# A change to a kernel

A Trainium2 kernel in Tile for eight cores. Each change is traced through the code before it is run; then its result is given, and at the end why.

## The inputs

From the reference program:

~~~python
kernel_name = 'mk_decoder_postln_d1_seqx_r4_f4fd8a'
~~~

The reference program's inputs, by name, type and shape, before any split over the cores:

~~~text
x: bfloat16 [4, 512, 512]
fside_BxS2xS2_0: bfloat16 [4, 512, 512]
ctx_1024: bfloat16 [4, 512, 256]
L0_attn_Wqkv: bfloat16 [512, 1536]
L0_attn_bqkv: bfloat16 [1536]
L0_attn_Wo: bfloat16 [512, 512]
L0_attn_bo: bfloat16 [512]
L0_ffn_gate_w: bfloat16 [16, 512]
L0_ffn_expert_bias: bfloat16 [16]
L0_ffn_w1: bfloat16 [16, 512, 352]
L0_ffn_w2: bfloat16 [16, 352, 512]
L0_ffn_w3: bfloat16 [16, 512, 352]
L0_ffn_sw1: bfloat16 [512, 704]
L0_ffn_sw2: bfloat16 [704, 512]
L0_ffn_sw3: bfloat16 [512, 704]
~~~

## The kernel

This version passes the check below.

~~~python
import numpy as np
import concourse.bass as bass
from concourse import mybir
from concourse.dve_ops import TENSOR_MUL_SAT
from concourse.masks import make_identity
BF = mybir.dt.bfloat16
F32 = mybir.dt.float32
F16 = mybir.dt.float16
OP = mybir.AluOpType
AF = mybir.ActivationFunctionType
AX = mybir.AxisListType
MAGIC = 1536.0
EPS_Q = 1e-6
FMAX = 3.4028234e38
GROUPS = [list(range(8))]
def input_shard_spec():
    b = ("core_a", "core_b")
    return {"x": (b, None, None), "fside_BxS2xS2_0": (b, None, None), "ctx_1024": (b, None, None)}
class K:
    def __init__(self, tc, ins, outs):
        self.tc, self.nc, self.ins, self.out = tc, tc.nc, ins, outs[0]
        self.n = 0
    def ps(self, shape, dt=F32, tag="ps", bufs=None):
        self.n += 1
        kw = {} if bufs is None else {"bufs": bufs}
        return self.psum.tile(shape, dt, tag=tag, name=f"ps{self.n}", **kw)
    def t(self, shape, dt, name, bufs=None, tag=None):
        self.n += 1
        kw = {} if bufs is None else {"bufs": bufs}
        return self.pool.tile(shape, dt, name=f"{name}_{self.n}", tag=tag or f"{name}_{self.n}", **kw)
    def copy(self, out, in_, eng):
        if eng == "v":
            self.nc.vector.tensor_copy(out, in_)
        else:
            self.nc.scalar.activation(out, in_, AF.Copy)
    def ag(self, o, i):
        tc = self.tc
        with tc.collective(replica_groups=GROUPS, shared_outs=[o], sems=1) as cc:
            (recv,) = cc.sems
            inc = cc.remote_dma_broadcast_einops(o, i, remote_sem=recv, repeat="R p f -> S p R f")
            cc.wait_inc(recv, 16, acquire=[o])
def kernel(tc, ins, outs):
    nc = tc.nc
    k = K(tc, ins, outs)
    V, S, G, T = nc.vector, nc.scalar, nc.gpsimd, nc.tensor
    out = outs[0]
    import ml_dtypes
    pp = np.arange(128)[:, None]
    ii = np.arange(128)[None, :]
    hm01 = np.zeros((2, 128, 2, 128), np.float32)
    hmneg = np.zeros((2, 128, 2, 128), np.float32)
    for h in range(2):
        own, oth = pp <= ii, pp <= ii + h - 1
        hm01[h] = np.stack([own, oth], 1)
        hmneg[h] = np.where(np.stack([own.T, oth.T], 1), 0.0, -30000.0)
    hm = np.stack([hm01, hmneg], 1).astype(ml_dtypes.bfloat16)
    mask_d = nc.inline_tensor(hm, name="cmask")
    cst_b = np.concatenate([np.broadcast_to(np.arange(256)[None], (128, 256)), (pp < ii)], 1)
    cstb_d = nc.inline_tensor(cst_b.astype(ml_dtypes.bfloat16), name="cstb")
    cst_f = np.concatenate([pp + 128 * np.arange(8)[None], np.broadcast_to(-2.4e-7 * np.arange(16)[None], (128, 16))], 1)
    cstf_d = nc.inline_tensor(cst_f.astype(np.float32), name="cstf")
    pid = nc.sync.partition_id()
    par = pid % 2
    order = tc.manual_schedule(engines={mybir.EngineType.PE, mybir.EngineType.SP})
    with order, tc.sbuf_pool(name="sb", bufs=1) as pool:
        k.pool = pool
        psA = tc.psum_pool(name="psA", bufs=2)
        k.psum = psA.__enter__()
        ps2 = lambda shape, dt=F32: k.ps(shape, dt, "s2", 3)
        t, ps = k.t, k.ps
        xk = t([128, 4, 512], BF, "xk", tag="xk")
        xv = ins["x"].rearrange("b (t p two) d -> (b two) p t d", two=2, p=128)
        nc.sync.dma_start(out=xk[:, 0:2, :], in_=xv[bass.ds(par, 1)].rearrange("o p t d -> p (o t) d"))
        nc.sync.dma_start(out=xk[:, 2:4, :], in_=xv[bass.ds(1 - par, 1)].rearrange("o p t d -> p (o t) d"))
        xo = xk[:, 0:2, :]
        wqkv = t([128, 4, 1536], BF, "wqkv", tag="T16")
        wq_v = ins["L0_attn_Wqkv"][:].rearrange("(c p) n -> p c n", p=128)
        for c in range(3):
            nc.sync.dma_start(out=wqkv[:, :, 512 * c : 512 * c + 512], in_=wq_v[:, :, 512 * c : 512 * c + 512])
        b12 = t([12, 128], BF, "b12")
        nc.scalar.dma_start(out=b12[:], in_=ins["L0_attn_bqkv"][:].rearrange("(c p) -> c p", p=128))
        bv = t([1, 512], BF, "bv")
        nc.scalar.dma_start(out=bv[:], in_=ins["L0_attn_bqkv"][1024:1536].rearrange("(o n) -> o n", o=1))
        bo = t([1, 512], BF, "bo")
        nc.scalar.dma_start(out=bo[:], in_=ins["L0_attn_bo"][:].rearrange("(o n) -> o n", o=1))
        mask = t([128, 2, 2, 128], BF, "mask")
        nc.sync.dma_start(out=mask[:], in_=mask_d[bass.ds(par, 1)].rearrange("o m p a n -> p (o m) a n"))
        wo = t([128, 4, 512], BF, "wo", tag="T4d")
        nc.sync.dma_start(out=wo[:], in_=ins["L0_attn_Wo"][:].rearrange("(c p) n -> p c n", p=128))
        w1q = t([128, 4, 512], BF, "w1q", tag="w1q")
        nc.sync.dma_start(out=w1q[:], in_=ins["fside_BxS2xS2_0"][0].rearrange("(c p) n -> p c n", p=128))
        w2q = t([128, 4, 256], BF, "w2q")
        nc.sync.dma_start(out=w2q[:], in_=ins["ctx_1024"][0].rearrange("(c p) n -> p c n", p=128))
        pair0 = nc.vector.partition_id() // 2 * 2
        gw = t([16, 512], BF, "gw")
        nc.scalar.dma_start(out=gw[:], in_=ins["L0_ffn_gate_w"][:])
        cstb = t([128, 384], BF, "cstb")
        nc.scalar.dma_start(out=cstb[:], in_=cstb_d[:])
        cstf = t([128, 24], F32, "cstf")
        nc.scalar.dma_start(out=cstf[:], in_=cstf_d[:])
        iota, triu, slotid = cstb[:, 0:256], cstb[:, 256:384], cstf[:, 0:8]
        eb = t([1, 16], BF, "eb")
        nc.scalar.dma_start(out=eb[:], in_=ins["L0_ffn_expert_bias"][:].rearrange("(o n) -> o n", o=1))
        SW1 = t([128, 4, 704], BF, "SW1")
        SW3 = t([128, 4, 704], BF, "SW3")
        SW2 = t([128, 6, 512], BF, "SW2")
        nc.sync.dma_start(out=SW1[:], in_=ins["L0_ffn_sw1"][:].rearrange("(c p) n -> p c n", p=128))
        nc.sync.dma_start(out=SW3[:], in_=ins["L0_ffn_sw3"][:].rearrange("(c p) n -> p c n", p=128))
        nc.sync.dma_start(out=SW2[:, 0:5, :], in_=ins["L0_ffn_sw2"][0:640, :].rearrange("(c p) n -> p c n", p=128))
        nc.sync.dma_start(out=SW2[0:64, 5, :], in_=ins["L0_ffn_sw2"][640:704, :])
        W1, W3 = {}, {}
        W2 = t([128, 8, 3, 512], BF, "W2", tag="W2")
        G.memset(W2[0:32, :, 2, :], 0.0)
        def load_w13(e, gate=None):
            W1[e] = t([128, 4, 352], BF, "W1", bufs=12, tag="W1")
            W3[e] = t([128, 4, 352], BF, "W3", bufs=12, tag="W3")
            if gate is not None:
                V.tensor_copy(W1[e][0:1, 0, 0:1], gate)
            nc.sync.dma_start(out=W1[e][:], in_=ins["L0_ffn_w1"][e].rearrange("(c p) i -> p c i", p=128))
            nc.sync.dma_start(out=W3[e][:], in_=ins["L0_ffn_w3"][e].rearrange("(c p) i -> p c i", p=128))
        def load_w2(e):
            nc.sync.dma_start(out=W2[:, e % 8, 0:2, :], in_=ins["L0_ffn_w2"][e][0:256, :].rearrange("(c p) d -> p c d", p=128))
            nc.sync.dma_start(out=W2[32:128, e % 8, 2, :], in_=ins["L0_ffn_w2"][e][256:352, :])
        def load_group(g, gate=None):
            for e in range(4 * g, 4 * g + 4):
                load_w13(e, gate if e == 4 * g else None)
                if g < 2:
                    load_w2(e)
        load_group(0)
        idb = t([128, 128], BF, "idb")
        make_identity(nc, idb[:])
        idf = t([128, 128], F32, "idf")
        make_identity(nc, idf[:])
        idh = t([128, 128], F16, "idh")
        make_identity(nc, idh[:])
        onesr = t([1, 128], BF, "onesr")
        V.memset(onesr[:], 1.0)
        onesf = t([128, 128], F32, "onesf")
        V.memset(onesf[:], 1.0)
        onesb = t([128, 128], BF, "onesb")
        G.memset(onesb[:], 1.0)
        zer = t([128, 128], BF, "zer")
        G.memset(zer[:], 0.0)
        epsln = t([128, 1], F32, "epsln")
        V.memset(epsln[:], 1e-5)
        dmy = t([1, 8], F32, "dmy")
        def act_table(i, func, after):
            S.activation(dmy[0:1, i : i + 1], after, func, scale=0.0)
        magic = t([128, 1], F32, "magic")
        V.memset(magic[:], MAGIC)
        wz = t([128, 512], BF, "wz", tag="wr")
        V.memset(wz[:], 0.0)
        def warm(n, rhs=None, lhsT=None, bank=None):
            if n == 0:
                return
            rhs = wz[:] if rhs is None else rhs
            p_ = k.ps([128, 512], F32, "wm", 1) if bank is None else bank
            for _ in range(n):
                T.matmul(p_[:, 0 : rhs.free_size()], lhsT=idb[:] if lhsT is None else lhsT, rhs=rhs, start=True, stop=True)
        warm(9, lhsT=wz[:, 0:128], bank=ps([128, 512]))
        bT = t([128, 12], F32, "bT")
        p_ = ps([128, 12], BF)
        T.transpose(p_[:], b12[:], idb[0:12, 0:12])
        V.tensor_copy(bT[:], p_[:])
        xT = t([128, 4, 512], BF, "xT", tag="T4b")
        for jj in range(2):
            for c2 in range(2):
                p_ = ps([128, 2, 2, 128], BF)
                for ci in range(2):
                    for j in range(2):
                        c = 2 * c2 + ci
                        T.transpose(p_[:, ci, j, :], xk[:, 2 * jj + j, 128 * c : 128 * c + 128], idb[:])
                k.copy(xT[:, 2 * c2 : 2 * c2 + 2, 256 * jj : 256 * jj + 256], p_[:].rearrange("p c j n -> p c (j n)"), "v" if c2 else "s")
        qT = t([128, 4, 256], BF, "qT", tag="hq0")
        kT = t([128, 4, 512], BF, "kT", tag="T4c")
        va = t([128, 4, 16, 33], BF, "va", tag="T7")
        V.memset(va[:, :, :, 32:33], 1.0)
        sc_q = 1.0 / float(np.sqrt(32.0))
        def qk_proj(c):
            p_ = ps([128, 256])
            for d in range(4):
                T.matmul(p_[:], lhsT=wqkv[:, d, 128 * c : 128 * c + 128], rhs=xT[:, d, 0:256], start=d == 0, stop=d == 3)
            V.tensor_scalar(qT[:, c, :], p_[:], bT[:, c : c + 1], sc_q, OP.add, OP.mult)
            p_ = ps([128, 512])
            for d in range(4):
                T.matmul(p_[:], lhsT=wqkv[:, d, 512 + 128 * c : 512 + 128 * c + 128], rhs=xT[:, d, :], start=d == 0, stop=d == 3)
            if c % 2:
                V.tensor_scalar(kT[:, c, :], p_[:], bT[:, 4 + c : 5 + c], None, OP.add)
            else:
                S.activation(kT[:, c, :], p_[:], AF.Identity, bias=bT[:, 4 + c : 5 + c])
        def v_proj(j):
            p_ = ps([128, 512])
            for d in range(4):
                T.matmul(p_[:], lhsT=xT[:, d, 128 * j : 128 * j + 128], rhs=wqkv[:, d, 1024:1536], start=d == 0, stop=False)
            T.matmul(p_[:], lhsT=onesr[:], rhs=bv[:], start=False, stop=True)
            V.tensor_copy(va[:, j, :, 0:32], p_[:].rearrange("p (h n) -> p h n", h=16))
        ao = t([128, 2, 16, 32], BF, "ao", tag="ao")
        rl = t([128, 2, 16], F32, "rl")
        m01 = mask[:, 0]
        pts = {}
        def scores(c, cc):
            for rp in range(2):
                s_ = ps2([128, 2, 512])
                for ri in range(2):
                    r = 32 * (2 * rp + ri)
                    for a in range(2):
                        T.matmul(s_[:, ri, 256 * a : 256 * a + 256], lhsT=kT[r : r + 32, c, 256 * a : 256 * a + 128], rhs=qT[r : r + 32, c, :], start=True, stop=True)
                pt = t([128, 2, 2, 2, 128], BF, "pt1", bufs=3 if c == 2 else 4, tag="y" if c == 2 else "pt1")
                S.activation(pt[:].rearrange("p r a b n -> p r (a b n)"), s_[:], AF.Exp)
                V.tensor_tensor(pt[:, :, :, 0, :], pt[:, :, :, 0, :], m01.unsqueeze(1).to_broadcast([128, 2, 2, 128]), OP.mult)
                pts[(c, rp)] = pt
        def late(cp):
            for rp in range(2):
                s_ = ps2([128, 2, 2, 2, 128])
                for ri in range(2):
                    r = 32 * (2 * rp + ri)
                    for ci in range(2):
                        for a in range(2):
                            c = 2 * cp + ci
                            T.matmul(s_[:, ri, ci, a, :], lhsT=kT[r : r + 32, c, 256 * a + 128 : 256 * a + 256], rhs=qT[r : r + 32, c, 128:256], start=True, stop=True)
                pt = t([128, 2, 2, 2, 128], BF, "pt2", bufs=3, tag="pt2")
                S.activation(pt[:].rearrange("p r c a n -> p (r c a n)"), s_[:].rearrange("p r c a n -> p (r c a n)"), AF.Exp)
                v = pt[:].rearrange("p r c a n -> p (r c) a n")
                V.tensor_tensor(v, v, m01.unsqueeze(1).to_broadcast([128, 4, 2, 128]), OP.mult)
                pts[("l", cp, rp)] = pt
        def av(cp, fill=0):
            for tt in range(2):
                if fill:
                    warm(fill, bank=ps([128, 512]))
                o_ = ps([128, 8, 33])
                for hh in range(8):
                    ci, rr = hh // 4, hh % 4
                    h = 8 * cp + hh
                    p1, p2 = pts[(2 * cp + ci, rr // 2)], pts[("l", cp, rr // 2)]
                    blocks = [(p1[:, rr % 2, a, tt, :], va[:, 2 * a, h, :]) for a in range(2)]
                    if tt:
                        blocks += [(p2[:, rr % 2, ci, a, :], va[:, 2 * a + 1, h, :]) for a in range(2)]
                    for i, (l_, r_) in enumerate(blocks):
                        T.matmul(o_[:, hh, :], lhsT=l_, rhs=r_, start=i == 0, stop=i == len(blocks) - 1)
                rv_ = rl[:, tt, 8 * cp : 8 * cp + 8]
                V.reciprocal(rv_, o_[:, :, 32])
                V.tensor_tensor(ao[:, tt, 8 * cp : 8 * cp + 8, :], o_[:, :, 0:32], rv_.unsqueeze(2).to_broadcast([128, 8, 32]), OP.mult)
        qk_proj(0)
        qk_proj(1)
        scores(0, 0)
        scores(1, 0)
        v_proj(0)
        v_proj(2)
        late(0)
        v_proj(1)
        v_proj(3)
        qk_proj(2)
        scores(2, 1)
        qk_proj(3)
        scores(3, 1)
        av(0)
        wmx = [t([128, 512], BF, "wmxa", tag="xqT"), t([128, 256], BF, "wmxb")]
        wab = t([128, 4, 512], BF, "wab", tag="T4b")
        U16 = mybir.dt.uint16
        for i, (w_, n) in enumerate(((w1q, 512), (w2q, 256))):
            V.tensor_scalar(wab[:, :, 0:n].bitcast(U16), w_[:].bitcast(U16), 0x7FFF, None, OP.bitwise_and)
            V.tensor_tensor(wab[:, 0:2, 0:n], wab[:, 0:2, 0:n], wab[:, 2:4, 0:n], OP.max)
            V.tensor_tensor(wmx[i][:], wab[:, 0, 0:n], wab[:, 1, 0:n], OP.max)
        late(1)
        aoT = t([128, 4, 256], BF, "aoT", tag="aoT")
        def ao_flip(c2):
            p_ = ps([128, 2, 2, 128], BF)
            for ci in range(2):
                for j in range(2):
                    T.transpose(p_[:, ci, j, :], ao[:, j].rearrange("p h n -> p (h n)")[:, 128 * (2 * c2 + ci) : 128 * (2 * c2 + ci) + 128], idb[:])
            k.copy(aoT[:, 2 * c2 : 2 * c2 + 2, :], p_[:].rearrange("p c j n -> p c (j n)"), "v")
        ao_flip(0)
        av(1, 3)
        warm(3, bank=ps([128, 512]))
        def attention_true_max():
            for tt in range(2):
                nj = 2 * (tt + 1)
                for h in range(16):
                    c, r = h // 4, 32 * (h % 4)
                    s_ = ps([128, nj, 128])
                    n = 0
                    for jb in range(tt + 1):
                        for a in range(2):
                            T.matmul(s_[:, n, :], lhsT=qT[r : r + 32, c, 128 * tt : 128 * tt + 128], rhs=kT[r : r + 32, c, 256 * a + 128 * jb : 256 * a + 128 * jb + 128], start=True, stop=True)
                            n += 1
                    sm = t([128, 4, 128], F32, "sm", bufs=4, tag="pt1")
                    if tt:
                        V.tensor_copy(sm[:, 0:2, :], s_[:, 0:2, :])
                    V.tensor_tensor(sm[:, nj - 2 : nj, :], s_[:, nj - 2 : nj, :], mask[:, 1], OP.add)
                    nm = t([128, 1], F32, "nm", bufs=2, tag="nm")
                    V.tensor_reduce(nm[:], sm[:, 0:nj, :], AX.XY, OP.max, negate=True)
                    pe = t([128, 4, 128], BF, "pe", bufs=4, tag="pt1")
                    S.activation(pe[:, 0:nj, :], sm[:, 0:nj, :], AF.Exp, bias=nm[:])
                    pt_ = ps([128, 4, 128], BF)
                    for j in range(nj):
                        T.transpose(pt_[:, j, :], pe[:, j, :], idb[:])
                    pt = t([128, 4, 128], BF, "ptf", bufs=3, tag="pt2")
                    V.tensor_copy(pt[:, 0:nj, :], pt_[:, 0:nj, :])
                    o_ = ps([128, 33])
                    for j in range(nj):
                        T.matmul(o_[:], lhsT=pt[:, j, :], rhs=va[:, 2 * (j % 2) + j // 2, h, :], start=j == 0, stop=j == nj - 1)
                    rs = t([128, 1], F32, "rs", bufs=2, tag="rs")
                    V.reciprocal(rs[:], o_[:, 32:33])
                    V.tensor_scalar(ao[:, tt, h, :], o_[:, 0:32], rs[:], None, OP.mult)
        psA.__exit__(None, None, None)
        psB = tc.psum_pool(name="psB", bufs=7)
        k.psum = psB.__enter__()
        flag = t([1, 1], mybir.dt.int32, "flag")
        act_table(0, AF.Sqrt, pts[("l", 1, 1)][0:1, 0, 0, 0, 0:1])
        def layernorm(src, dst, tagn):
            for i in range(2):
                st = t([128, 6], F32, "lnst", bufs=2, tag="lnst")
                mv = t([128, 2], F32, "lnmv", bufs=2, tag="lnmv")
                sd = t([128, 1], F32, "lnsd", bufs=2, tag="lnsd")
                rstd = t([128, 1], F32, "lnr", bufs=2, tag="lnr")
                V.bn_stats(st[:], src[i])
                V.bn_aggr(mv[:], st[:])
                S.activation(sd[:], mv[:, 1:2], AF.Sqrt, bias=epsln[:])
                V.reciprocal(rstd[:], sd[:])
                if i == 0:
                    nmr = t([128, 1], F32, "lnm", bufs=2, tag="lnm")
                    V.scalar_tensor_tensor(nmr[:], mv[:, 0:1], -1.0, rstd[:], OP.mult, OP.mult)
                    S.activation(dst[i], src[i], AF.Identity, bias=nmr[:], scale=rstd[:])
                else:
                    V.tensor_scalar(dst[i], src[i], mv[:, 0:1], rstd[:], OP.subtract, OP.mult)
        def amax_tok(src, nch, dst, cols):
            for i in range(2):
                p_ = ps([128, nch, 128])
                for c in range(nch):
                    T.transpose(p_[:, c, :], src[i][:, 128 * c : 128 * c + 128], idf[:])
                V.tensor_reduce(cols[:, i, :], p_[:], AX.X, OP.max, apply_absolute_value=True)
            V.tensor_tensor(dst, cols[:, 0, :], cols[:, 1, :], OP.max)
        cols1 = t([128, 2, 4], F32, "cols1")
        x1 = t([128, 2, 512], F32, "x1", tag="x1")
        send1 = t([128, 4], F32, "send1")
        def post_attn(mid=lambda: None):
            pp_ = [ps([128, 512]) for _ in range(2)]
            st = t([128, 2, 6], F32, "pst", bufs=2, tag="pst")
            mv = t([128, 2, 2], F32, "pmv", bufs=2, tag="pmv")
            sd = t([128, 2, 2], F32, "psd", bufs=2, tag="psd")
            nmr = t([128, 1], F32, "lnm", bufs=2, tag="lnm")
            for tt in range(2):
                T.matmul(pp_[tt][:], lhsT=idb[:], rhs=xo[:, tt, :], start=True, stop=False)
                T.matmul(pp_[tt][:], lhsT=onesr[:], rhs=bo[:], start=False, stop=False)
                for c in range(4):
                    T.matmul(pp_[tt][:], lhsT=aoT[:, c, 128 * tt : 128 * tt + 128], rhs=wo[:, c, :], start=False, stop=c == 3)
                V.bn_stats(st[:, tt, :], pp_[tt][:])
                V.bn_aggr(mv[:, tt, :], st[:, tt, :])
                S.activation(sd[:, tt, 0:1], mv[:, tt, 1:2], AF.Sqrt, bias=epsln[:])
                if tt == 0:
                    V.reciprocal(sd[:, 0, 1:2], sd[:, 0, 0:1])
                    V.scalar_tensor_tensor(nmr[:], mv[:, 0, 0:1], -1.0, sd[:, 0, 1:2], OP.mult, OP.mult)
                    S.activation(x1[:, 0, :], pp_[0][:], AF.Identity, bias=nmr[:], scale=sd[:, 0, 1:2])
                    mid()
            V.reciprocal(sd[:, 1, 1:2], sd[:, 1, 0:1])
            V.tensor_scalar(x1[:, 1, :], pp_[1][:], mv[:, 1, 0:1], sd[:, 1, 1:2], OP.subtract, OP.mult)
            amax_tok([x1[:, 0, :], x1[:, 1, :]], 4, send1[:], cols1)
        rwi = t([128, 6], F32, "rwi")
        def w_max(i, lo, hi):
            p_ = ps([128, hi - lo, 128], BF)
            for c in range(hi - lo):
                T.transpose(p_[:, c, :], wmx[i][:, 128 * c : 128 * c + 128], idb[:])
            V.tensor_reduce(rwi[:, lo:hi], p_[:], AX.X, OP.max, apply_absolute_value=True)
        def early():
            ok = t([128, 32], F32, "ok")
            okc = t([128, 1], F32, "okc")
            rlf = rl[:].rearrange("p a h -> p (a h)")
            V.tensor_scalar(ok[:], rlf, 1e20, None, OP.is_lt)
            V.scalar_tensor_tensor(ok[:], rlf, 1e-30, ok[:], OP.is_gt, OP.mult)
            V.tensor_reduce(okc[:], ok[:], AX.X, OP.add)
            okc_.append(okc)
        def mid():
            w_max(0, 0, 4)
            okp = ps([1, 1])
            T.matmul(okp[:], lhsT=okc_[0][:], rhs=onesf[:, 0:1], start=True, stop=True)
            V.tensor_scalar(flag[:], okp[:], 4095.5, None, OP.is_lt)
        okc_ = []
        with tc.manual_schedule(engines={mybir.EngineType.DVE, mybir.EngineType.Activation}):
            ao_flip(1)
            early()
            post_attn(mid)
        rw1, rw2 = rwi[:, 0:4], rwi[:, 4:6]
        def w_inv(lo, hi):
            V.tensor_scalar(rwi[:, lo:hi], rwi[:, lo:hi], EPS_Q, None, OP.max)
            V.reciprocal(rwi[:, lo:hi], rwi[:, lo:hi])
        w_inv(0, 4)
        bad = nc.values_load(flag[0:1, 0:1], engines=[mybir.EngineType.PE, mybir.EngineType.DVE, mybir.EngineType.Activation, mybir.EngineType.Pool, mybir.EngineType.SP], min_val=0, max_val=1)
        with tc.If(bad > 0, preferred_fallthrough_block=False):
            attention_true_max()
            ao_flip(0)
            ao_flip(1)
            post_attn()
            warm(10, bank=ps([128, 512]))
        def bcast_row(col, n, eng, tagn="dg"):
            p_ = ps([128, n, 128])
            dg = t([128, 4, 128], F32, tagn, bufs=1, tag=tagn)
            for c in range(0, n, 2):
                if eng is V:
                    V.tensor_tensor(dg[:, c : c + 2, :], idf[:].unsqueeze(1).to_broadcast([128, 2, 128]), col[:, c : c + 2].unsqueeze(2).to_broadcast([128, 2, 128]), OP.mult)
                else:
                    for i in range(c, c + 2):
                        S.activation(dg[:, i, :], idf[:], AF.Copy, scale=col[:, i : i + 1])
                T.matmul(p_[:, c : c + 2, :], lhsT=onesf[:], rhs=dg[:, c : c + 2, :], start=True, stop=True)
            return p_[:].rearrange("p a b -> p (a b)")
        def smooth_quant(xs_in, wq, rw, nd, tagn, send, gate_group, post=None):
            nch = nd // 128
            allm = t([128, 8, nch], F32, f"allm{tagn}")
            k.ag(allm[:], send[:])
            ax = t([128, nch], F32, f"ax{tagn}")
            V.tensor_tensor(ax[:], allm[:, bass.ds(pair0, 1), :].rearrange("p o c -> p (o c)"), allm[:, bass.ds(pair0 + 1, 1), :].rearrange("p o c -> p (o c)"), OP.max)
            raw = t([128, nch], F32, f"raw{tagn}")
            V.scalar_tensor_tensor(raw[:], ax[:], EPS_Q, rw, OP.max, OP.mult)
            sv = t([128, nch], F32, f"sv{tagn}")
            S.activation(sv[:], raw[:], AF.Sqrt)
            V.tensor_scalar(sv[:], sv[:], EPS_Q, None, OP.max)
            rv = t([128, nch], F32, f"rv{tagn}")
            V.reciprocal(rv[:], sv[:])
            s_row = bcast_row(sv, nch, V)
            r_row = bcast_row(rv, nch, S, "dg2")
            load_group(gate_group, allm[0:1, 0, 0:1])
            rrow = t([128, nd], F32, "rrow", tag="wr")
            S.activation(rrow[:], r_row, AF.Copy)
            scales = t([128, 6], F32, f"scl{tagn}")
            invs = t([128, 6], F32, f"inv{tagn}")
            mxs = t([128, 6], F32, f"mxs{tagn}")
            xqT = t([128, nch, 2, 128], BF, f"xqT{tagn}", tag="xqT")
            wqT = t([128, nch, 4, 128], BF, f"wqT{tagn}", tag="xk")
            ys, qs = {}, {}
            def scaled(i):
                if i < 4:
                    ys[i] = t([128, nd], F32, "y", bufs=3, tag="y")
                    V.tensor_tensor(ys[i][:], wq[:, i, :], s_row, OP.mult)
                else:
                    ys[i] = t([128, nd], F32, "yx", tag=f"hq{i - 4}")
                    G.tensor_tensor(ys[i][:], xs_in[i - 4], rrow[:], OP.mult)
            def row_max(i):
                c = slice(i, i + 1)
                V.tensor_reduce(mxs[:, c], ys[i][:], AX.X, OP.max, apply_absolute_value=True)
                V.tensor_scalar(scales[:, c], mxs[:, c], EPS_Q, 1.0 / 127.0, OP.max, OP.mult)
                V.reciprocal(invs[:, c], scales[:, c])
            def quant(i, nwarm):
                q = t([128, nd], F16, "q", bufs=3, tag="q")
                S.activation(q[:], ys[i][:], AF.Identity, bias=magic[:], scale=invs[:, i : i + 1])
                p_ = ps([128, nch, 128], F16)
                for c in range(nch):
                    T.transpose(p_[:, c, :], q[:, 128 * c : 128 * c + 128], idh[:])
                qs[i] = p_
                warm(nwarm, q[:], idh[:])
            def unmagic(i, eng):
                dst = wqT[:, :, i, :] if i < 4 else xqT[:, :, i - 4, :]
                if eng is S:
                    S.activation(dst, qs[i][:], AF.Copy, bias=-MAGIC)
                else:
                    V.tensor_scalar(dst, qs[i][:], -MAGIC, None, OP.add)
            dgw = t([128, 4, 128], F32, "dgw", tag="dg")
            wrow = []
            def w_diag(i):
                G.tensor_scalar(dgw[:, i, :], idf[:], scales[:, i : i + 1], None, OP.mult)
            def w_bcast(i):
                if not wrow:
                    wrow.append(ps([128, 4, 128]))
                T.matmul(wrow[0][:, i : i + 2, :], lhsT=onesf[:], rhs=dgw[:, i : i + 2, :], start=True, stop=True)
            scaled(4)
            scaled(5)
            scaled(0)
            row_max(0)
            quant(0, 2)
            w_diag(0)
            scaled(1)
            row_max(1)
            quant(1, 2)
            w_diag(1)
            unmagic(0, S)
            scaled(2)
            row_max(2)
            quant(2, 2)
            w_diag(2)
            unmagic(1, V)
            scaled(3)
            row_max(3)
            quant(3, 1)
            w_diag(3)
            unmagic(2, S)
            row_max(4)
            quant(4, 0)
            row_max(5)
            w_bcast(0)
            quant(5, 0)
            w_bcast(2)
            unmagic(3, V)
            unmagic(4, S)
            unmagic(5, V)
            wr = t([128, 512], F32, "wr", tag="wr")
            S.activation(wr[:], wrow[0][:].rearrange("p a b -> p (a b)"), AF.Copy)
            if tagn == "1":
                act_table(1, AF.Silu, wr[0:1, 0:1])
            hs = []
            for i in range(2):
                p_ = ps([128, 512])
                for c in range(nch):
                    T.matmul(p_[:], lhsT=xqT[:, c, i, :], rhs=wqT[:, c].rearrange("p a b -> p (a b)"), start=c == 0, stop=c == nch - 1)
                h_ = t([128, 512], F32, f"hq{i}", tag=f"hq{i}")
                V.scalar_tensor_tensor(h_[:], p_[:], scales[:, 4 + i : 5 + i], wr[:], OP.mult, OP.mult)
                hs.append(h_)
                if post is not None:
                    post(i, h_)
            return hs
        order2 = tc.manual_schedule(engines={mybir.EngineType.DVE, mybir.EngineType.Activation})
        order2.__enter__()
        h1 = smooth_quant([x1[:, 0, :], x1[:, 1, :]], w1q, rw1, 512, "1", send1, 1)
        a = t([128, 2, 256], F32, "a", tag="aoT")
        for i in range(2):
            sg = t([128, 256], F32, "sg", bufs=2, tag="sg")
            S.activation(sg[:], h1[i][:, 0:256], AF.Silu)
            V.tensor_tensor(a[:, i, :], sg[:], h1[i][:, 256:512], OP.mult)
        act_table(2, AF.Sqrt, sg[0:1, 0:1])
        send2 = t([128, 2], F32, "send2")
        cols2 = t([128, 2, 2], F32, "cols2")
        amax_tok([a[:, 0, :], a[:, 1, :]], 2, send2[:], cols2)
        w_max(1, 4, 6)
        w_inv(4, 6)
        gwT = t([128, 4, 16], BF, "gwT")
        p_ = ps([128, 4, 16], BF)
        for c in range(4):
            T.transpose(p_[:, c, :], gw[:, 128 * c : 128 * c + 128], idb[0:16, 0:16])
        V.tensor_copy(gwT[:], p_[:])
        ebr = t([128, 16], F32, "ebr")
        p_ = ps([128, 16])
        T.matmul(p_[:], lhsT=onesr[:], rhs=eb[:], start=True, stop=True)
        V.tensor_tensor(ebr[:], p_[:], cstf[:, 8:24], OP.add)
        x2p = t([128, 2, 512], F32, "x2p", tag="T4b")
        x2 = t([128, 2, 512], F32, "x2", tag="T4d")
        x2T = t([128, 4, 256], BF, "x2T", tag="w1q")
        x2L = t([128, 4, 256], BF, "x2L", tag="T4c")
        gm = t([128, 2, 8], F32, "gm")
        V.memset(gm[:], -1e30)
        offB = t([128, 17], F32, "offB")
        V.memset(offB[:, 16:17], 1e9)
        ln2 = {}
        def flip(src, dst, j, eng):
            p_ = ps([128, 4, 128], BF)
            for c in range(4):
                T.transpose(p_[:, c, :], src[:, j, 128 * c : 128 * c + 128], idb[:])
            k.copy(dst[:, :, 128 * j : 128 * j + 128], p_[:], eng)
        def post2(i, h_):
            if i == 1:
                ln2["xh"] = xh = t([128, 2, 512], BF, "xh", tag="hq0")
                mv, sd, rstd = ln2[0]
                V.reciprocal(rstd[:], sd[:])
                nmr = t([128, 1], F32, "lnm", bufs=2, tag="lnm")
                V.scalar_tensor_tensor(nmr[:], mv[:, 0:1], -1.0, rstd[:], OP.mult, OP.mult)
                S.activation(x2[:, 0, :], x2p[:, 0, :], AF.Identity, bias=nmr[:], scale=rstd[:])
                S.activation(xh[:, 0, :], x2[:, 0, :], AF.Copy)
            st = t([128, 6], F32, "lnst", bufs=2, tag="lnst")
            mv = t([128, 2], F32, "lnmv", bufs=2, tag="lnmv")
            sd = t([128, 1], F32, "lnsd", bufs=2, tag="lnsd")
            rstd = t([128, 1], F32, "lnr", bufs=2, tag="lnr")
            V.tensor_tensor(x2p[:, i, :], h_[:], x1[:, i, :], OP.add)
            V.bn_stats(st[:], x2p[:, i, :])
            V.bn_aggr(mv[:], st[:])
            S.activation(sd[:], mv[:, 1:2], AF.Sqrt, bias=epsln[:])
            ln2[i] = (mv, sd, rstd)
            if i == 1:
                ln2["xl"] = xl = t([128, 2, 512], BF, "xl", tag="hq1")
                V.tensor_tensor(xl[:, 0, :], x2[:, 0, :], xh[:, 0, :], OP.subtract)
                V.reciprocal(rstd[:], sd[:])
                V.tensor_scalar(x2[:, 1, :], x2p[:, 1, :], mv[:, 0:1], rstd[:], OP.subtract, OP.mult)
                S.activation(xh[:, 1, :], x2[:, 1, :], AF.Copy)
                act_table(3, AF.Sigmoid, xh[0:1, 1, 0:1])
        smooth_quant([a[:, 0, :], a[:, 1, :]], w2q, rw2, 256, "2", send2, 2, post2)
        xh, xl = ln2["xh"], ln2["xl"]
        flip(xh, x2T, 0, "v")
        flip(xl, x2L, 0, "v")
        V.tensor_tensor(xl[:, 1, :], x2[:, 1, :], xh[:, 1, :], OP.subtract)
        flip(xh, x2T, 1, "v")
        flip(xl, x2L, 1, "v")
        lg = ps([128, 2, 16])
        for j in range(2):
            for n, src in enumerate((x2T, x2L)):
                for c in range(4):
                    T.matmul(lg[:, j, :], lhsT=src[:, c, 128 * j : 128 * j + 128], rhs=gwT[:, c, :], start=n == 0 and c == 0, stop=n == 1 and c == 3)
        sc = t([128, 2, 16], F32, "sc")
        S.activation(sc[:], lg[:], AF.Sigmoid)
        act_table(4, AF.Silu, sc[0:1, 0, 0:1])
        scb = t([128, 2, 16], F32, "scb")
        V.tensor_tensor(scb[:], sc[:], ebr[:].unsqueeze(1).to_broadcast([128, 2, 16]), OP.add)
        V.tensor_reduce(gm[:, :, 0:4], scb[:].rearrange("p t (g e) -> p t g e", g=4), AX.X, OP.max)
        top = t([128, 2, 8], F32, "top")
        gsel = t([128, 2, 4], F32, "gsel")
        msk = t([128, 2, 16], F32, "msk")
        top4 = t([128, 2, 8], F32, "top4")
        for j in range(2):
            V.max(top[:, j, :], gm[:, j, :])
            V.tensor_scalar(gsel[:, j, :], gm[:, j, 0:4], top[:, j, 1:2], 1.0, OP.is_ge, OP.subtract)
        V.scalar_tensor_tensor(
            msk[:].rearrange("p t (g e) -> p (t g) e", g=4),
            gsel[:].rearrange("p t g -> p (t g)").unsqueeze(2).to_broadcast([128, 8, 4]),
            1e30,
            scb[:].rearrange("p t (g e) -> p (t g) e", g=4),
            OP.mult,
            OP.add,
        )
        selb = t([128, 2, 32], BF, "selb")
        nsel = t([128, 2, 16], F32, "nsel")
        for j in range(2):
            V.max(top4[:, j, :], msk[:, j, :])
            V.tensor_scalar(selb[:, j, 0:16], msk[:, j, :], top4[:, j, 3:4], None, OP.is_ge)
        ci = t([128, 2, 16], F32, "ci")
        for j in range(2):
            V.tensor_tensor_scan(ci[:, j, :], onesf[:, 0:16], selb[:, j, 0:16], 0.0, OP.mult, OP.add)
        V.tensor_tensor(selb[:, :, 16:32], ci[:], selb[:, :, 0:16], OP.subtract)
        V.tensor_scalar(nsel[:], selb[:, :, 0:16], -1000.0, 1000.0, OP.mult, OP.add)
        U = [ps([128, 2, 256]) for _ in range(3)] + [k.ps([128, 2, 256], F32, "wm", 1)]
        Y = [ps([128, 2, 256]) for _ in range(2)]
        flat = lambda b: b[:].rearrange("p a b -> p (a b)")
        nu = [0]
        def next_u():
            nu[0] += 1
            return U[(nu[0] - 1) % 4]
        def up_shared(c):
            n = 128 if c < 5 else 64
            u = next_u()
            for m, w in ((0, SW1), (1, SW3)):
                for d in range(4):
                    T.matmul(u[0:n, m, :], lhsT=w[:, d, 128 * c : 128 * c + n], rhs=x2T[:, d, :], start=d == 0, stop=d == 3)
            h_ = t([128, 256], BF, "hc", bufs=3, tag="pt2")
            sg = t([128, 256], BF, "sgc", bufs=3, tag="q")
            S.activation(sg[0:n], u[0:n, 0, :], AF.Silu)
            return h_[0:n], u[0:n, 1, :], sg[0:n], c
        def mul_shared(h_, u, sg, c):
            V.tensor_tensor(h_, u, sg, OP.mult)
        def down_shared(h_, u, sg, c):
            n = 128 if c < 5 else 64
            for j in range(2):
                T.matmul(flat(Y[j]), lhsT=h_[:, 128 * j : 128 * j + 128], rhs=SW2[0:n, c, :], start=c == 0, stop=c == 5)
        sh = [up_shared(0), up_shared(1)]
        mul_shared(*sh[0])
        cp = ps([128, 64])
        T.matmul(cp[:, 0:16], lhsT=triu, rhs=selb[:, 0, 0:16], start=True, stop=True)
        T.matmul(cp[:, 16:32], lhsT=onesb[:], rhs=selb[:, 0, 0:16], start=True, stop=False)
        T.matmul(cp[:, 16:32], lhsT=triu, rhs=selb[:, 1, 0:16], start=False, stop=True)
        for j in range(2):
            T.matmul(cp[:, 32:64], lhsT=onesb[:], rhs=selb[:, j, :], start=j == 0, stop=j == 1)
        I32 = mybir.dt.int32
        offi = t([1, 16], I32, "offi")
        cnti = t([1, 16], I32, "cnti")
        rk = t([128, 2, 16], F32, "rk")
        V.tensor_scalar(offi[:], cp[0:1, 48:64], 1024.0, None, OP.min)
        V.tensor_tensor(rk[:], cp[:, 0:32].rearrange("p (j e) -> p j e", j=2), nsel[:], OP.add)
        ET = mybir.EngineType
        why = "clamped when it is computed"
        _, offs = nc.values_load_multi_w_load_instructions(offi[0:1, 1:16], engines=[ET.DVE, ET.Activation, ET.Pool], min_val=0, max_val=1024, skip_runtime_bounds_check_because=why)
        win = lambda e: slice(0, 256) if e == 0 else bass.ds(offs[e - 1], 256)
        V.tensor_scalar(cnti[:], cp[0:1, 32:48], 1.0, 256.0, OP.max, OP.min)
        V.tensor_copy(offB[:, 0:16], cp[:, 48:64])
        P = [t([128, 1280], BF, "P0", tag="T4c"), t([128, 1280], BF, "P1", tag="xk")]
        todo = list(range(16))
        def build_P(n):
            for _ in range(min(n, len(todo))):
                e = todo.pop(0)
                for j in range(2):
                    V.tensor_scalar(P[j][:, win(e)], iota, rk[:, j, e : e + 1], None, OP.is_equal)
        build_P(2)
        mul_shared(*sh[1])
        for c in range(2, 6):
            down_shared(*sh[c - 2])
            sh.append(up_shared(c))
            build_P(4)
            mul_shared(*sh[c])
        _, cnts = nc.values_load_multi_w_load_instructions(cnti[0:1, :], engines=[ET.PE, ET.DVE], min_val=1, max_val=256, skip_runtime_bounds_check_because=why)
        sr = [T.shape_register(e) for e in range(16)]
        sv = [V.shape_register(e) for e in range(16)]
        for e in range(0, 16, 4):
            T.move_shape(sr[e : e + 4], [[(1, cnts[e + i])] for i in range(4)])
        for c in (4, 5):
            down_shared(*sh[c])
        zb = t([128, 2, 512], BF, "zb", tag="aoT")
        for j in range(2):
            S.activation(zb[:, j, :], flat(Y[j]), AF.Copy)
        xg = t([128, 4, 1280], BF, "xg", tag="T16")
        G.memset(xg[:, :, 1024:1280], 0.0)
        xge = {0: xg[:, :, 0:256]}
        yT = [t([128, 2, 1280], BF, "yTa", tag="T4b"), t([128, 2, 1280], BF, "yTb", tag="T4d")]
        wslot = t([128, 8], F32, "wslot")
        PT = t([128, 8, 256], BF, "PT", tag="x1")
        def gather(half, d):
            u = next_u()
            for j in range(2):
                T.matmul(flat(u), lhsT=xh[:, j, 128 * d : 128 * d + 128], rhs=P[j][:, 512 * half : 512 * half + 512], start=j == 0, stop=j == 1)
            k.copy(xg[:, d, 512 * half : 512 * half + 512], flat(u), "v" if d % 2 else "s")
        def slot_weights():
            sel = t([128, 2, 16], F32, "sel")
            V.tensor_tensor(sel[:], selb[:, :, 0:16], sc[:], OP.mult)
            wsum = t([128, 2], F32, "wsum")
            V.tensor_reduce(wsum[:], sel[:], AX.X, OP.add)
            V.reciprocal(wsum[:], wsum[:])
            cwb = t([128, 2, 16], BF, "cwb")
            V.tensor_tensor(cwb[:], sel[:], wsum[:].unsqueeze(2).to_broadcast([128, 2, 16]), OP.mult)
            wp = ps([128, 8, 16])
            for s in range(8):
                for j in range(2):
                    T.matmul(wp[:, s, :], lhsT=P[j][:, 128 * s : 128 * s + 128], rhs=cwb[:, j, :], start=j == 0, stop=j == 1)
            ge = t([128, 8, 17], F32, "ge")
            V.tensor_tensor(ge[:], slotid.unsqueeze(2).to_broadcast([128, 8, 17]), offB[:].unsqueeze(1).to_broadcast([128, 8, 17]), OP.is_ge)
            V.tensor_tensor(ge[:, :, 0:16], ge[:, :, 0:16], ge[:, :, 1:17], OP.subtract)
            V.tensor_tensor(ge[:, :, 0:16], ge[:, :, 0:16], wp[:], OP.mult)
            V.tensor_reduce(wslot[:], ge[:, :, 0:16], AX.X, OP.add)
        def flip_P(s0):
            p_ = ps([128, 4, 256], BF)
            for s in range(4):
                for j in range(2):
                    T.transpose(p_[:, s, 128 * j : 128 * j + 128], P[j][:, 128 * (s0 + s) : 128 * (s0 + s) + 128], idb[:])
            k.copy(PT[:, s0 : s0 + 4, :], p_[:], "v")
        def fetch(e):
            if 0 < e < 16:
                x_ = t([128, 4, 256], BF, "xge", bufs=3, tag="y")
                (V if e < 3 else G).tensor_copy(x_[:], xg[:, :, win(e)])
                xge[e] = x_[:]
        def up(e, c, h_):
            u = next_u()
            lo = (0, 128, 224)[c]
            for m, w in ((0, W1[e]), (1, W3[e])):
                for d in range(4):
                    T.matmul(u[:, m, :].shape_from_register(sr[e]), lhsT=w[:, d, lo : lo + 128], rhs=xge[e][:, d, :].shape_from_register(sr[e]), start=d == 0, stop=d == 3)
            sg = t([128, 256], BF, "sgc", bufs=3, tag="q")
            S.activation(sg[:], u[:, 0, :], AF.Silu)
            V.custom_op(TENSOR_MUL_SAT, out=h_[:, c, :].shape_from_register(sv[e]), in0=u[:, 1, :].shape_from_register(sv[e]), in1=sg[:].shape_from_register(sv[e]), s0=FMAX, s1=-FMAX)
        def down(e, c, h_):
            for d in range(4):
                T.matmul(Y[2 * (e % 2) + d // 2][:, d % 2, :].shape_from_register(sr[e]), lhsT=W2[:, e % 8, c, 128 * d : 128 * d + 128], rhs=h_[:, c, :].shape_from_register(sr[e]), start=c == 0 and d % 2 == 0, stop=c == 2 and d % 2 == 1)
            if c < 2:
                return
            for i in range(2):
                k.copy(yT[i][:, :, win(e)], Y[2 * (e % 2) + i][:], "v" if i or e % 4 == 3 else "s")
            if e < 8:
                load_w2(e + 8)
            if e < 4:
                load_w13(e + 12)
        pend = []
        def step(e, c, h_):
            up(e, c, h_)
            pend.append((e, c, h_))
            if len(pend) > 3:
                down(*pend.pop(0))
        he = lambda: t([128, 3, 256], BF, "he", bufs=3, tag="pt2")
        for d in range(4):
            gather(0, d)
        for e in range(0, 16, 4):
            V.move_shape(sv[e : e + 4], [[(1, cnts[e + i])] for i in range(4)])
        h_ = he()
        step(0, 0, h_)
        gather(1, 0)
        gather(1, 1)
        step(0, 1, h_)
        gather(1, 2)
        gather(1, 3)
        step(0, 2, h_)
        fetch(1)
        flip_P(0)
        fetch(2)
        flip_P(4)
        slot_weights()
        Y += [ps([128, 2, 256]) for _ in range(2)]
        for b in (2, 3):
            T.matmul(flat(Y[b]), lhsT=zer[:], rhs=xh[:, 0, :], start=True, stop=True)
        fetch(3)
        for e in range(1, 16):
            h_ = he()
            for c in range(3):
                step(e, c, h_)
            fetch(e + 3)
        yps = [flat(U[0]), flat(U[1])]
        for j in range(2):
            for n, src in enumerate((xh, xl, zb)):
                T.matmul(yps[j], lhsT=idb[:], rhs=src[:, j, :], start=n == 0, stop=False)
        while pend:
            down(*pend.pop(0))
        warm(4, xh[:, 0, :], idb[:], flat(U[2]))
        U[2:] = []
        Y.clear()
        def combine(s, yb):
            for j in range(2):
                T.matmul(yps[j], lhsT=PT[:, s, 128 * j : 128 * j + 128], rhs=yb, start=False, stop=s == 7)
        for s in range(8):
            p_ = ps([128, 4, 128], BF)
            for d in range(4):
                T.transpose(p_[:, d, :], yT[d // 2][:, d % 2, 128 * s : 128 * s + 128], idb[:])
            if s % 2 == 0:
                yb = t([128, 2, 512], BF, "yb", bufs=4, tag="pt1")
            dst, src = yb[:, s % 2, :], p_[:].rearrange("p c n -> p (c n)")
            if s in (1, 3, 5):
                S.activation(dst, src, AF.Copy, scale=wslot[:, s : s + 1])
            else:
                V.tensor_scalar(dst, src, wslot[:, s : s + 1], None, OP.mult)
            if s == 5:
                act_table(5, AF.Sqrt, dst[0:1, 0:1])
            pend.append((s, dst))
            if len(pend) > 2:
                combine(*pend.pop(0))
        while pend:
            combine(*pend.pop(0))
        xf = t([128, 2, 512], BF, "xf", tag="ao")
        layernorm(yps, [xf[:, 0, :], xf[:, 1, :]], "3")
        order2.__exit__(None, None, None)
        ya = t([128, 8, 1024], BF, "ya", tag="W2")
        k.ag(ya[:], xf[:].rearrange("p t d -> p (t d)"))
        ov = out.rearrange("b (t p two) d -> b two p t d", two=2, p=128)
        for r in range(8):
            [nc.sync, nc.scalar][r % 2].dma_start(out=ov[r // 2][r % 2], in_=ya[:, r, :].rearrange("p (t d) -> p t d", t=2))
        psB.__exit__(None, None, None)
~~~

## The check

Each version is built for the chip and then run in the instruction-level simulator with its race detector on. The run must end, and the outputs must be finite and agree with the reference within bounds. A version can fail by a data race, a semaphore race, a deadlock, NaN or inf, wrong values, a read of memory that it has not written, or a refusal by the build. The simulator fills memory that was never written with NaN and refuses most reads of bytes that still belong to an earlier tile. Tile gives a tile its slot at its first write; tiles of one tag take their slots in the order in which the code first writes them, while other ready work may be reordered; a deadlock over slots is found when the kernel is built. The race detector takes semaphore waits and drains, with what follows from them, as order. Queue order serves between TensorE's matmuls and transposes, except in the row-tile case below; on another engine it does not order a compute instruction's write after an earlier compute instruction's read, whatever the distance. It also counts as data races, when nothing orders them, two engines on one PSUM bank and 32-partition quadrant, reads included; two matmuls from different row tiles of one tiling mode into one bank and quadrant; and two Pool instructions in which different Q7 cores both read or both write the same 16 partitions, the cores being counted from each operand's start partition. A wait on an engine's compute instruction covers its earlier compute instructions. Most reads of SBUF or PSUM bytes last written under another tensor's name are refused, padding included.

## Change 1, to the kernel above

~~~diff
--- before.py
+++ after.py
@@ -2,6 +2,8 @@
 import concourse.bass as bass
 from concourse import mybir
 from concourse.dve_ops import TENSOR_MUL_SAT
+from concourse.kernels.custom_comms.operand import get_peer_info
+from concourse.libnrt import PhysicalAddress, logical_to_physical_core_id
 from concourse.masks import make_identity
 BF = mybir.dt.bfloat16
 F32 = mybir.dt.float32
@@ -799,12 +801,25 @@
                 combine(*pend.pop(0))
         while pend:
             combine(*pend.pop(0))
-        xf = t([128, 2, 512], BF, "xf", tag="ao")
-        layernorm(yps, [xf[:, 0, :], xf[:, 1, :]], "3")
+        xf = [t([128, 512], BF, f"xf{h}", tag=f"hq{h}") for h in range(2)]
+        layernorm(yps, [xf[0][:], xf[1][:]], "3")
         order2.__exit__(None, None, None)
-        ya = t([128, 8, 1024], BF, "ya", tag="W2")
-        k.ag(ya[:], xf[:].rearrange("p t d -> p (t d)"))
+        ya = [t([128, 8, 512], BF, "ya0", tag="T16"), t([128, 8, 512], BF, "ya1", tag="W2")]
+        with tc.collective(replica_groups=GROUPS, shared_outs=[ya[0][:], ya[1][:]], sems=2) as cc:
+            for arm in tc.SwitchCoreId([mybir.EngineType.Pool], n=256):
+                rank, node = arm.logical % 8, arm.node_id_4
+                at = lambda r: PhysicalAddress.from_phys(logical_to_physical_core_id(arm.logical - rank + r, node), node_id=node)
+                if rank:
+                    peer = get_peer_info(arm.pa, at(0))
+                    for h in range(2):
+                        cc.remote_dma(ya[h][:, rank, :], xf[h][:], remote_sem=cc.sems[h], pid=peer.peer_pid, routing_id=peer.peer_routing_id, dma_engine_mask=peer.peer_dma_mask)
+                else:
+                    cc.wait_entry_barrier(synchronizes=[ya[0][:], ya[1][:]])
+                    inc = sum(get_peer_info(at(r), arm.pa).peer_dma_mask.bit_count() for r in range(1, 8))
+                    for h in range(2):
+                        cc.wait_inc(cc.sems[h], inc, acquire=[ya[h][:]])
         ov = out.rearrange("b (t p two) d -> b two p t d", two=2, p=128)
-        for r in range(8):
-            [nc.sync, nc.scalar][r % 2].dma_start(out=ov[r // 2][r % 2], in_=ya[:, r, :].rearrange("p (t d) -> p t d", t=2))
+        for h in range(2):
+            for r in range(8):
+                [nc.sync, nc.scalar][r % 2].dma_start(out=ov[r // 2][r % 2][:, h, :], in_=xf[h][:] if r == 0 else ya[h][:, r, :])
         psB.__exit__(None, None, None)
~~~

### Trace

1. The hunks, in order.
   - Imports: `get_peer_info`, `PhysicalAddress` and `logical_to_physical_core_id` are added. They touch no memory.
   - `xf`: one tile `[128, 2, 512]` in tag `ao` becomes two tiles `[128, 512]` BF in tags `hq0` and `hq1`.
   - `layernorm(yps, ...)`: same call, with destinations `xf[0][:]` and `xf[1][:]`.
   - `ya`: one tile `[128, 8, 1024]` in tag `W2` becomes `ya0` `[128, 8, 512]` in `T16` and `ya1` in `W2`.
   - `k.ag(ya[:], ...)`: removed. In its place is a collective with two semaphores and one arm per core on Pool. Arms with `rank` nonzero send; the arm with `rank` 0 waits.
   - Output loop: 8 DMAs become 16, reading `xf[h]` for `r == 0` and `ya[h][:, r, :]` otherwise.

2. Slots of `xf`. A `[128, 512]` BF tile is 1024 bytes per partition. `hq0` already holds `h_`, `[128, 512]` F32, 2048 bytes, and `hq1` likewise, so no slot grows. The tiles before them are `xh` (`hq0`) and `xl` (`hq1`). Does any read of `xh` come after the write of `xf[0]`? Readers of `xh` are `gather`, the zero matmuls into `Y[2]` and `Y[3]`, the `yps` matmuls and `warm(4, xh[:, 0, :], ...)`. All are written before `layernorm`. Closed: the slot waits for those readers, and none of them needs `xf`.

3. Does that slot wait make a cycle under `order2`? The first write of `xf[0]` is the Activation instruction in `layernorm` with `i == 0`. It reads `yps[0]`, whose last matmul is in `combine(7, ...)`. PE passes the `warm` and the `yps` matmuls before that. So the release of `xh` precedes a dependency that already existed. `xf[1]` is a DVE write after the same matmuls. No cycle.

4. Slots of `ya`. `ya0` is 8 × 512 × 2 = 8192 bytes. `T16` held `wqkv` (4 × 1536 × 2 = 12288 bytes) and `xg` (10240 bytes), so it fits. `ya1` is also 8192 bytes, in `W2` of 8 × 3 × 512 × 2 = 24576 bytes. The last readers are the `fetch(15)` copy of `xg` (`fetch(16)` and beyond do nothing) and the last `down` matmuls. Both come before the final layer norm. Space closes.

5. Output shapes. `ov[r // 2][r % 2]` is `p t d`, and `[:, h, :]` gives `[128, 512]`. `ya[h][:, r, :]` is `[128, 512]`, as is `xf[h][:]`. In the old form `xf` flattened as `(t d)`, so `h` is `t`. On rank 0, `r = 0` takes its own `xf[h]`, and `r = 1` and `r = 7` take columns 1 and 7. The 16 destinations are disjoint. All source bytes are BF, so no cast is asked of the sync or scalar queue. Closed for rank 0.

6. Semaphores on rank 0. Each sender with `rank` 1 to 7 issues two remote DMAs, half `h` on `cc.sems[h]`. The receiver waits for `inc`, the sum of the bit counts of the seven peers' masks, on each semaphore. Could half 1's arrivals fill half 0's wait? No: `sems=2`, and each half has its own. Could the wait pass with one sender missing? The full sum needs every engine of all seven. The Trainium skill's DMA page says only the full count means the data has landed, and here the full count is asked for. The internals of `remote_dma` and of the entry barrier are not printed. Nothing in the printed lines contradicts the count.

7. May a sender write before rank 0's slot is free? Only rank 0's arm calls `cc.wait_entry_barrier(synchronizes=[...])`; the sender arm goes straight to `cc.remote_dma`. Whether `remote_dma` itself waits for the receiver's readiness is in lines left out. No finding rests on it.

8. Who writes `ya` on the other cores? Take rank 1. Its arm runs `cc.remote_dma(ya[h][:, 1, :], xf[h][:], ...)`, with `peer` computed between `arm.pa` and `at(0)`. The destination is therefore rank 0's SBUF. Rank 1 receives nothing: no arm sends to `at(1)`, and the only send target is `at(0)`. Rank 4 and rank 7 repeat this. So on cores 1 to 7 no instruction, local or remote, writes any byte of `ya0` or `ya1`.

9. Do those cores read `ya`? The output loop stands after the `with tc.collective` block, outside the `SwitchCoreId` arms, and under no condition on rank. For `r = 1, h = 0` each core issues on `nc.scalar` a DMA with `in_=ya[0][:, 1, :]`; for `r = 2`, on `nc.sync` with `ya[0][:, 2, :]`; the last is `ya[1][:, 7, :]`. Core 1 thus performs 14 reads of `ya` bytes.

10. What lies in those bytes on core 1? `ya0` sits in the slot of tag `T16`, whose last contents are `xg`, written by the `gather` copies and `G.memset(xg[:, :, 1024:1280], 0.0)`. `ya1` sits in the slot of `W2`, last written by `load_w2` and the memset of `W2[0:32, :, 2, :]`. Either way the bytes were written under another tensor's name. The check refuses such a read. Before the change, `k.ag` broadcast to every core and waited with `acquire=[o]`, so every column was written on each of the eight cores.

11. Could declaring `shared_outs=[ya[0][:], ya[1][:]]` close this? It tells the scheduler that the collective produces `ya`, so Tile can give the tiles slots. It moves no data to ranks 1 to 7. `acquire=[ya[h][:]]` is in the rank 0 arm only, so it cannot mark the bytes on a sender either.

12. What if the stale read were let through? Cores 1 to 7 would store `xg` and expert weights into their `out`, and row `r = 0` would hold their own `xf`. Whether only core 0's output is compared is not printed; if it is, core 0's values would be right. The read itself still fails on the senders. This ranks second.

13. Other places. The output DMA and the remote DMA both read `xf[h]` on senders, and two reads do not conflict. The arms run on Pool and touch no PSUM. All operands are SBUF tiles.

14. Weighing. Slots, shapes and counts hold for rank 0. The certain fault is that cores 1 to 7 run unconditional output DMAs from `ya` tiles which nothing wrote on those cores, over bytes of `xg` and `W2`. It is met on any schedule, at the first output DMA with `r` nonzero. The remaining doubt is that unseen lines of the collective mark the shared outputs as written everywhere and that only core 0 is compared. The forecast is a refused read of another tile's bytes.

Verdict before the run: it reads memory that it has not written, or goes out of bounds (chance of passing: 19 in 100).

### Result

The version read memory that it had not written, or went out of bounds.

~~~text
concourse.bass_interp.WorkerFailure: Worker process crashed during simulation: 2 (exit code 1), 3 (exit code 1), 4 (exit code 1), 5 (exit code 1), 6 (exit code 1), 8 (exit code 1)
Worker 2 raised RuntimeError: Attempt to read data for sbuf tensor ya0_679_3183 (id: 476) accessed memory that's potentially conflicting with
- xg_555_2156 (line 32, id: 365)
(The other workers' errors are in this exception's `raised`, and on stderr.)
~~~

## Why change 1 failed

Another version passed the same check. Against the failing version:

~~~diff
--- before.py
+++ after.py
@@ -819,7 +819,8 @@
                     for h in range(2):
                         cc.wait_inc(cc.sems[h], inc, acquire=[ya[h][:]])
         ov = out.rearrange("b (t p two) d -> b two p t d", two=2, p=128)
-        for h in range(2):
-            for r in range(8):
-                [nc.sync, nc.scalar][r % 2].dma_start(out=ov[r // 2][r % 2][:, h, :], in_=xf[h][:] if r == 0 else ya[h][:, r, :])
+        with tc.If(pid == 0):
+            for h in range(2):
+                for r in range(8):
+                    nc.sync.dma_start(out=ov[r // 2][r % 2][:, h, :], in_=xf[h][:] if r == 0 else ya[h][:, r, :])
         psB.__exit__(None, None, None)
~~~

On cores 1 to 7 nothing writes `ya`. Every nonzero `rank` sends `cc.remote_dma(ya[h][:, rank, :], xf[h][:], ...)` to the peer `at(0)`, and no arm sends to any other core. The output loop stands after the `SwitchCoreId` arms and under no test of rank, so each core reads `ya[h][:, r, :]` for `r` from 1 to 7 in both halves: 14 DMAs. On a sender those reads meet the slot's earlier tile. `ya0` has tag `T16`, last held by `xg`, the pair that worker 2 names; the read is likely the one of `ya[0][:, 1, :]`.

`wait_inc` with `acquire=` makes later reads and writes of those buffers wait for a count and moves no data; a join that pads the other arms' totals gives senders no bytes either. The deciding rule is the check's own: most reads of SBUF or PSUM bytes last written under another tensor's name are refused, these among them.

The repair's `with tc.If(pid == 0):` leaves those reads to the one core whose `ya` is filled. That cures the fault, since senders no longer read `ya`; its pass shows that their stores were not needed. The repair also moves the odd `r` to `nc.sync`; a change of queue alone writes no bytes on a sender.

On a chip the senders would store old `xg` and `W2` bytes into their `out`. Whether `out` is private to a core, or read back, is not printed, so harm to the result is unclear.

The trace in hindsight. The forecast was right. Step 8 decided it (no arm sends to `at(1)`), with step 9's 14 unconditional reads and step 10's `T16` slot, which the message names.

Step 1, "the arm with `rank` 0 waits", is false as to `wait_inc`, which by default executes nothing: the later reads of `ya` wait. What `wait_entry_barrier` holds is not printed. Step 2, "Readers of `xh` are", leaves out the `xl` subtractions, the `flip` transposes and `act_table(3, ...)`; all precede `layernorm`, so its close stands.

Steps 6 and 7 rested on left-out lines. The result settles steps 11 and 12: `shared_outs` does not make a sender's `ya` readable. The second fault of step 12, stale stores by senders, is absent from the passing version. The printed message does not name the `ya1` read over `W2`, and the other workers' errors are not printed.

To carry over. When an all-core broadcast becomes a gather to one core, check that every later read of the gathered buffer is confined to the core that receives it: a declared wait or shared output writes nothing on the senders.
